# A change to a kernel

A Trainium2 kernel in raw Bass. Each change is traced through the code before it is run; then its result is given, and at the end why.

## The inputs

The reference program's inputs, by name, type and shape:

~~~text
x: float32 [2, 512, 128]
ctx_1024: float32 [2, 77, 128]
g_xattn: float32 [4]
g_ffn: float32 [4]
L0_xattn_Wq: float32 [128, 128]
L0_xattn_Wk: float32 [128, 128]
L0_xattn_Wv: float32 [128, 128]
L0_xattn_Wp: float32 [128, 128]
L0_xattn_focusing_factor: float32 []
L0_ffn_norm_weight: float32 [128]
L0_ffn_router_weight: float32 [16, 128]
L0_ffn_router_bias: float32 [16]
L0_ffn_fc1_weight: float32 [16, 512, 128]
L0_ffn_fc1_bias: float32 [16, 512]
L0_ffn_fc2_weight: float32 [16, 128, 512]
L0_ffn_fc2_bias: float32 [16, 128]
L1_xattn_Wq: float32 [128, 128]
L1_xattn_Wk: float32 [128, 128]
L1_xattn_Wv: float32 [128, 128]
L1_xattn_Wo: float32 [128, 128]
L1_xattn_pre_g: float32 [128]
L1_xattn_pre_b: float32 [128]
L1_xattn_ln_g: float32 [128]
L1_xattn_ln_b: float32 [128]
L1_ffn_Wq: float32 [128, 128]
L1_ffn_bq: float32 [128]
L1_ffn_Wk: float32 [128, 128]
L1_ffn_bk: float32 [128]
L1_ffn_Wv: float32 [128, 128]
L1_ffn_bv: float32 [128]
L1_ffn_Wo: float32 [128, 128]
L1_ffn_bo: float32 [128]
L1_ffn_Wg: float32 [128, 8]
L1_ffn_bg: float32 [8]
L1_ffn_W1: float32 [8, 128, 512]
L1_ffn_b1: float32 [8, 512]
L1_ffn_W2: float32 [8, 512, 128]
L1_ffn_b2: float32 [8, 128]
L1_ffn_g1: float32 [128]
L1_ffn_be1: float32 [128]
L1_ffn_g2: float32 [128]
L1_ffn_be2: float32 [128]
L2_xattn_W_q: float32 [128, 128]
L2_xattn_W_k: float32 [128, 128]
L2_xattn_W_v: float32 [128, 128]
L2_xattn_W_o: float32 [128, 128]
L2_xattn_b_o: float32 [128]
L2_ffn_router_w: float32 [128, 9]
L2_ffn_router_b: float32 [9]
L2_ffn_w1: float32 [8, 128, 512]
L2_ffn_w2: float32 [8, 512, 128]
L3_xattn_ln_gamma: float32 [128]
L3_xattn_ln_beta: float32 [128]
L3_xattn_w_q: float32 [128, 1024]
L3_xattn_w_kv: float32 [128, 2048]
L3_xattn_w_out: float32 [1024, 128]
L3_xattn_b_out: float32 [128]
L3_xattn_gate: float32 [1]
L3_ffn_w_router: float32 [128, 8]
L3_ffn_w1: float32 [8, 128, 512]
L3_ffn_b1: float32 [8, 512]
L3_ffn_w2: float32 [8, 512, 128]
L3_ffn_b2: float32 [8, 128]
~~~

## The kernel

This version passes the check below. Parts that the changes do not touch are left out, as marked.

~~~python
from contextlib import ExitStack
import numpy as np
import concourse.bass as bass
from concourse import mybir
F32 = mybir.dt.float32
BF16 = mybir.dt.bfloat16
U32 = mybir.dt.uint32
ALU = mybir.AluOpType
ACT = mybir.ActivationFunctionType
AX = mybir.AxisListType
P = 128
D = 128
B = 2
N = 512
T = B * N
NT = T // P
HT = NT // B
C = 77
F = 512
FC = F // P
SLOTS = 64
E0 = 16
E = 8
PAIRS = E0 // 2
KEEP = 5
EPS = 1e-5
RING = 6
# ... lines 28 to 30 left out
CROSS_KEPT = 12000
UNITS0, QUERIES0, VW0 = {1: 0, 2: NT, 3: 3 * NT}, {1: 0, 2: B, 3: 2 * B}, {1: 0, 2: B, 3: 3 * B}
UPW = 2 * F + FC
BLOCKS = 15
ALL = B * BLOCKS
# ... lines 36 to 42 stand in the diff
           ("L3x_wq", 1024), ("L3x_wk", 1024), ("L3x_wv", 1024), ("L3x_wout", 1024), ("L3f_router", E),
           ("pre_g", 1), ("pre_b", 1), ("L3_gamma", 1), ("L3_beta", 1),
           ("bq", 1), ("bqR", 1), ("bk", 1), ("bkR", 1)]
R_PARTS = [("g_xattn", 4), ("g_ffn", 4), ("gate", 1), ("focus", 1), ("norm_weight", D), ("ln_g", D), ("ln_b", D),
# ... lines 47 to 53 stand in the diff
    for name, n in parts:
        out[name] = (at, n)
        at += n
    return out, at
W_AT, W_COLS = columns(W_PARTS)
# ... lines 59 to 61 left out
C_FIRST = C_AT["cos"][0]
def shape_constants():
    c = np.zeros((P, C_COLS), np.float32)
    def put(name, a):
        at, n = C_AT[name]
        c[0:a.shape[0], at:at + n] = a
    p = np.arange(P)
    put("ident", np.eye(P))
    put("mask16", p[:, None] // 8 == np.arange(16)[None])
    put("mask8", p[:, None] // 16 == np.arange(8)[None])
    put("mask2", p[:, None] // 64 == np.arange(2)[None])
    put("blocks", p[:, None] // 8 == p[None] // 8)
    put("order8", np.tile(7 - np.arange(8), (P, 1)))
    put("order9", np.tile(8 - np.arange(9), (P, 1)))
    inv = 1.0 / 10000.0 ** (np.arange(0, 8, 2, dtype=np.float32) / np.float32(8))
    freqs = np.arange(N, dtype=np.float32)[:, None] * inv.astype(np.float32)[None]
    emb = np.concatenate([freqs, freqs], -1).astype(np.float32)
    sign = np.where(np.arange(8) < 4, -1.0, 1.0)
    put("cos", np.repeat(np.cos(emb).T, 16, 0))
    put("sin", np.repeat((np.sin(emb) * sign).T, 16, 0))
    put("iota", np.tile(1 + np.arange(SLOTS), (P, 1)))
    sel = np.zeros((E0, PAIRS, P))
# ... lines 84 to 89 stand in the diff
        return np.ascontiguousarray(bits).view(np.float32)
    put("tri", halves(p[:, None] < p[None]))
    put("ones16", halves(np.ones((P, P), bool)))
    put("base8", np.tile(P * np.arange(E), (P, 1)))
    put("over8", np.tile(P * (E - 1) - P * np.arange(E), (P, 1)))
    put("later", np.tile(np.arange(LATER), (P, 1)))
    put("spare", BLOCKS * P + P * np.arange(HT)[None] + p[:, None])
    return c
def build(nc, wpack, rpack, cpack, ones_in, ctx_rows, x_in, up0, up, b_l0, b2_l1, b2_l3, scratch, rows, out):
    with ExitStack() as ctx:
        def sb(name, shape, dt=F32):
            return ctx.enter_context(nc.sbuf_tensor(name, shape, dt))
        sems = {}
        def sem(name):
            if name not in sems:
                sems[name] = ctx.enter_context(nc.semaphore(name))
            return sems[name]
        Wt = sb("Wt", [P, W_COLS])
# ... lines 108 to 114 stand in the diff
        XH = sb("XH", [P, NT, D])
        HTR = sb("HTR", [P, T])
        Y = sb("Y", [P, NT, D])
        YT = sb("YT", [P, T])
        ACC = sb("ACC", [P, NT, D])
# ... lines 120 to 128 left out
        OT = sb("OT", [P, N])
        GL = sb("GL", [P, NT, 16])
        GM = sb("GM", [P, NT, 16])
        GR = sb("GR", [P, NT, 16])
        GC = sb("GC", [P, NT, 16])
# ... lines 134 to 136 left out
        COMBT = sb("COMBT", [16, T])
        TMP = sb("TMP", [P, N])
        TMP2 = sb("TMP2", [P, N])
        RK = sb("RK", [P, N])
        RG = sb("RG", [P, N])
        SM = sb("SM", [P, 64])
        BIG = sb("BIG", [P, 22528])
        PS = ctx.enter_context(nc.psum_tensor("PS", [P, 8, 512], F32))
        def w(name, a=0, b=None):
            at, n = W_AT[name]
            return Wt[:, at + a:at + (n if b is None else b)]
# ... lines 148 to 150 left out
        def c(name, rows=P):
            at, n = C_AT[name]
            return Ct[0:rows, at:at + n]
        ident = c("ident")
        big_at = [0]
        def big(rows, cols, dt=F32):
            n = cols if dt == F32 else (cols + 1) // 2
            a = BIG[0:rows, big_at[0]:big_at[0] + n]
            big_at[0] += n
            assert big_at[0] <= 22528, big_at[0]
            return a if dt == F32 else a.bitcast(dt)
        big_at[0] = 0
        KF = big(C, B * D).rearrange("p (b d) -> p b d", b=B)
        FT = [[big(rows, n) for _ in range(2)] for rows, n in ((C, B * D), (P, N), (P, N))]
        VA = big(C, B * (D + 2)).rearrange("p (b d) -> p b d", b=B)
        KVM = big(P, B * (D + 16)).rearrange("p (b d) -> p b d", b=B)
# ... lines 167 to 177 stand in the diff
        WP = big(P, NT * 48, BF16).rearrange("p (t i e) -> p t i e", t=NT, i=3)
        XET = YT
        GSL = big(P, PAIRS)
        HST = [XH[:, n * HT:n * HT + HT, :] for n in range(B)]
        YP = big(P, PAIRS * 3 * D, BF16).rearrange("p (q i d) -> p q i d", q=PAIRS, i=3)
        def cross_buffers(at, tiles_at, k, heads, chunks):
            units = heads // 8
            big_at[0] = at
            vt = [big(P, B * units * UW).rearrange("p (b u w) -> p b u w", b=B, u=units) for _ in range(2 if k == 3 else 1)]
            raw = [big(P, chunks * B * C).rearrange("p (c b k) -> p c b k", c=chunks, b=B) for _ in range(2)]
# ... lines 188 to 190 left out
            kt = big(P, B * heads * C).rearrange("p (b h k) -> p b h k", b=B, h=heads)
            vw = big(P, B * units * UW).rearrange("p (b u i d) -> p b u i d", b=B, u=units, i=UB)
            if k == 1:
                big_at[0] = 0
            sc = [big(P, UW) for _ in range(4)]
            pt = [big(P, UW) for _ in range(3)]
# ... lines 197 to 199 left out
            qc = big(P, chunks * T).rearrange("p (b c n) -> p b c n", b=B, c=chunks)
            return dict(vt=vt, raw=raw, kt=kt, vw=vw, sc=sc, pt=pt, qc=qc)
        CROSS = {1: cross_buffers(16592, 0, 1, 8, 1), 2: cross_buffers(FC * N * 2, 0, 2, 16, 1),
                 3: cross_buffers(FC * N * 2, 0, 3, 16, 8)}
        big_at[0] = 0
        QS = big(75, 16 * T, BF16).rearrange("p (h t) -> p h t", h=16)
        KS = big(75, 16 * T, BF16).rearrange("p (h t) -> p h t", h=16)
        VS = big(P, NT * 16 * 32).rearrange("p (t h d) -> p t h d", t=NT, h=16)
        flat_acc = ACC[:, :, :].rearrange("p t d -> p (t d)")
        PIE = [RINGW[:, j, 0:512].bitcast(BF16) for j in range(6)]
        PR = [a[:, n * N:(n + 1) * N] for a in (YT[:, :], flat_acc) for n in (0, 1)] + [big(P, N) for _ in range(4)]
        TURNED = [RG[:, :], RK[:, :]]
        flat_y = Y[:, :, :].rearrange("p t d -> p (t d)")
        PARTS = [[RG[:, :], flat_y[:, 0:N], flat_y[:, N:2 * N]], [RK[:, :], YT[:, 0:N], YT[:, N:2 * N]]]
        def high(a):
            return a.bitcast(BF16).rearrange("p (n i) -> p n i", i=2)[:, :, 1]
        def big_from(at, rows, cols):
            big_at[0] = at
            return big(rows, cols)
        big_at[0] = 1024
        XT = [big(P, FC * P) for _ in range(2)]
        HBLK = [big(P, FC * P).rearrange("p (c s) -> p c s", c=FC) for _ in range(2)]
# ... lines 222 to 230 left out
        class Route:
            def __init__(self, b):
# ... lines 233 to 243 left out
                self.hot = [GS[:, half(b), 0:E + 1], GL[:, half(b), 0:E + 1]]
# ... lines 245 to 247 left out
        MTS = sb("MTS", [12, 2, N], BF16)
        MT = [MTS[:, i, :] for i in range(2)]
        FS = sb("FS", [P, 3, 12])
        MPB = sb("MPB", [P, HT, 3, 4], BF16)
        def bc(ap, n, axis):
            a = ap.unsqueeze(axis)
            shape = list(a.shape)
            shape[axis] = n
            return a.to_broadcast(shape)
        def half(b):
            return slice(HT * b, HT * b + HT)
        def cols(b):
            return slice(N * b, N * b + N)
# ... lines 261 to 307 left out
            def do(self, ins):
                ins.then_inc(self.s, 1)
                self.n += 1
                self.eng.wait_ge(self.s, self.n)
# ... lines 312 to 322 left out
        def _(sp):
# ... lines 324 to 328 left out
            sp.dma_start(B0[:, :], b_l0).then_inc(sem("rest_loaded"), 16)
# ... lines 330 to 333 left out
            def load_experts(lo, hi):
                for n in range(lo, hi):
                    if n >= RING:
                        sp.wait_ge(sem("expert_used"), n - RING + 1)
                    sp.dma_start(RINGW[:, n % RING, :], up0[n] if n < E0 else up[n - E0]).then_inc(sem(f"expert_loaded{n % RING}"), 16)
# ... lines 339 to 342 left out
            def spill(b, which):
                blocks = scratch[which].rearrange("(i j p) t -> i j p t", i=3, j=3)
                for n in range(3):
# ... lines 346 to 349 left out
                    sp.dma_start(to[:, :, cols(b)].rearrange("r p t -> p r t"), src).then_inc(sem(f"spilled{b}_{which}"), 16)
            def stack(b, which, heads, signal):
                rows = scratch[which].rearrange("(r h) t -> r h t", h=16)
                for lo, hi in ((0, 64), (64, 72)):
                    sp.dma_start((QS, KS)[which][lo:hi, heads, cols(b)], rows[lo:hi, heads, cols(b)]).then_inc(sem(signal), 16)
# ... lines 355 to 367 left out
            for g in range(8):
                sp.wait_ge(sem("max_rows"), g + 1)
                b, h0 = g // 4, 4 * (g % 4)
                sp.dma_start(QS[72:75, h0:h0 + 4, cols(b)], MT[g % 2]).then_inc(sem(f"max_stacked{g % 2}"), 16)
# ... lines 372 to 375 left out
            def load_block(n):
# ... lines 377 to 386 left out
                else:
                    sp.wait_ge(sem("expert_used"), E0)
                r = E0 + n
                sp.dma_start(RINGW[:, r % RING, :], src).then_inc(sem(f"expert_loaded{r % RING}"), 16)
            def load_rows(k, b):
# ... lines 392 to 396 left out
                for n, (lo, hi) in enumerate(((0, 4), (4, 8), (8, BLOCKS))):
                    src = rows[b][lo * P:hi * P, :].rearrange("(n p) d -> p n d", p=P)
                    sp.dma_start(rows_in(k, lo, hi), src).then_inc(sem(f"rows_loaded{b}_{n}"), 16)
# ... lines 400 to 421 left out
        def _(pool):
# ... lines 423 to 454 left out
            def cross_setup(k, heads, chunks):
                x = CROSS[k]
                for ch in range(chunks):
# ... lines 458 to 460 left out
                    pool.wait_ge(sem("x_kv_raw"), (k - 1) + ch // 3 + 1)
# ... lines 462 to 471 left out
            def cross_units(k, heads):
# ... lines 473 to 475 left out
                for u in range(NT * heads // 8):
# ... lines 477 to 484 left out
                    nc.gpsimd.tensor_tensor(s, s, bc(REC[:, u % 4, :], C, 2), ALU.mult).then_inc(sem("x_p_normed"), 1)
# ... lines 486 to 576 left out
        def _(act):
            st = Steps(act, sem("act_step"))
            inputs_ready(act)
            nc.scalar.activation(IDB[:, :], ident, ACT.Copy).then_inc(sem("idb_ready"), 1)
# ... lines 581 to 583 left out
            def transposed(b, dst, scale=None, bias=None, bank=None):
                turns[0] += 1
                act.wait_ge(sem("tp_done"), turns[0])
                src = PS[:, 6 + b if bank is None else bank, :]
                if scale is None:
                    ins = nc.scalar.activation(dst[:, cols(b)], src, ACT.Copy)
                else:
                    ins = nc.scalar.activation(dst[:, cols(b)], src, ACT.Identity, bias=bias, scale=scale)
                ins.then_inc(sem("tr_ready"), 1)
            def cross_raw(k, r, chunks):
# ... lines 594 to 599 left out
                ins.then_inc(sem("x_kv_raw"), 1)
# ... lines 601 to 607 left out
            def cross_tiles(k, heads, chunks, scale, turn_in):
# ... lines 609 to 623 left out
                for s in range(units + 3):
                    if k == 3 and 2 * HT <= s < units - 1:
                        unit_query(s + 1)
                    if s < units:
# ... lines 628 to 632 left out
                        for h in range(4, 8):
                            e = a[:, h * C:(h + 1) * C]
                            raw = e if k == 1 else PS[:, 2 * (s % 2) + 1, (h - 4) * C:(h - 3) * C]
                            ins = nc.scalar.activation(e, raw, ACT.Exp, bias=NTOP[:, s % 2, h:h + 1],
# ... lines 637 to 653 left out
                    if k > 1 and s == HALF_STEP + 2:
                        transposed(0, HTR)
                    if k > 1 and s == ROUTE_AT:
                        half_exp(k, 0)
            def half_exp(k, b):
                act.wait_ge(sem("router_shifted"), 1 + route(k, b) + 1)
                n = routed(k)
                nc.scalar.activation(GM[:, half(b), 0:n], GL[:, half(b), 0:n], ACT.Exp).then_inc(sem("router_exp"), 1)
            def focus_ln(fi, rows, groups):
                t1, t2 = FT[fi]
                act.wait_ge(sem("focus_abs"), fi + 1)
                nc.scalar.activation(t1, t2, ACT.Ln, bias=SM[0:rows, 63:64]).then_inc(sem("focus_ln"), 1)
            def focus_exp(fi, rows, groups):
                t1, t2 = FT[fi]
                act.wait_ge(sem("focus_max"), fi + 1)
                for g in range(groups):
                    ins = nc.scalar.activation(t2[:, g * D:(g + 1) * D], t1[:, g * D:(g + 1) * D], ACT.Exp,
                                               bias=FS[0:rows, fi, 4 + g:5 + g], accum_out=FS[0:rows, fi, 8 + g:9 + g])
                ins.then_inc(sem("focus_exp"), 1)
            for b in range(B):
                transposed(b, HTR)
# ... lines 675 to 679 left out
                transposed(b, QT)
            for b in range(B):
                transposed(b, YT)
            rest_ready(act)
# ... lines 684 to 690 stand in the diff
                nc.scalar.activation(GM[:, :, 0:n], GL[:, :, 0:n], ACT.Exp).then_inc(sem("router_exp"), 1)
            act.wait_ge(sem("ctx_turned"), 1)
            nc.scalar.activation(CTXN[:, :], PS[:, 5, 0:B * C], ACT.Identity, bias=w("pre_b"), scale=w("pre_g"))\
                .then_inc(sem("ctxn_ready"), 1)
            router_exp(0, E0)
            cross_raw(1, 0, 1)
            for n in range(2):
                act.wait_ge(sem("gathered"), n + 1)
                nc.scalar.activation(XET[:, cols(n)], PS[:, 4 + n, :], ACT.Copy).then_inc(sem("gathered_ready"), 1)
# ... lines 700 to 703 left out
            for q in range(PAIRS):
# ... lines 705 to 707 left out
                for j in range(2):
                    for ch in range(FC):
                        at = ch * P + j * SLOTS
                        bias = RINGW[:, (2 * q + j) % RING, 2 * F + ch:2 * F + ch + 1]
                        ins = nc.scalar.activation(HST[q % 2][:, ch, j * SLOTS:(j + 1) * SLOTS],
                                                   PS[:, q % 2, at:at + SLOTS], ACT.Gelu, bias=bias)
# ... lines 714 to 718 left out
            slots_out(PAIRS - 1)
            def blocks(k, func):
# ... lines 721 to 725 left out
                if k > 1:
                    transposed(1, HTR)
                    half_exp(k, 1)
                rows_out(0)
                for n in range(ALL):
# ... lines 731 to 733 left out
                    else:
                        for ch in range(FC):
                            ins = nc.scalar.activation(HBLK[n % 2][:, ch, :], PS[:, 1 + n % 2, ch * P:(ch + 1) * P], func,
                                                       bias=RINGW[:, ring_slot(base + n), 2 * F + ch:2 * F + ch + 1])
# ... lines 738 to 741 left out
                    if k == 1 and n - 1 == TURN_AT:
                        transposed(1, HTR)
                    if k == 1 and n - 1 == LOGITS_AT:
                        half_exp(k, 1)
                    if k in GATED and n - 1 in COMB_AT:
                        b = COMB_AT.index(n - 1)
                        act.wait_ge(sem("comb_turned"), GATED[k] + b + 1)
                        nc.scalar.activation(COMBT[0:E, cols(b)], PS[0:E, 5, :], ACT.Copy).then_inc(sem("combt_ready"), 1)
# ... lines 750 to 757 left out
            cross_tiles(1, 8, 1, 1.0 / np.sqrt(128.0), lambda b: transposed(b, HTR, w("pre_g"), w("pre_b"), bank=6))
# ... lines 759 to 762 left out
            for b in range(B):
                transposed(b, HTR)
                if b == 0:
                    for b2 in range(B):
                        clear = VS[:, half(b2), :, :].rearrange("p t h d -> p t (h d)")
                        nc.scalar.activation(clear, bc(c("cos"), HT, 1), ACT.Copy, scale=0.0).then_inc(sem("v_cleared"), 1)
                    for n in range(6):
                        act.wait_ge(sem("parted"), n + 1)
                        nc.scalar.activation(PIE[n][:, cols(0)], high(PARTS[n // 3][n % 3]), ACT.Copy).then_inc(sem("packed"), 1)
# ... lines 772 to 782 left out
            for g in range(8):
                for i in range(16):
# ... lines 785 to 788 left out
                    nc.scalar.activation(PR[idx % 8], PS[:, 4 + idx % 2, :], ACT.Exp, scale=1.0 / np.sqrt(8.0))\
# ... lines 790 to 808 left out
        def _(dve):
# ... lines 810 to 824 left out
            def ln_apply(b, src, earlier=0):
                dve.wait_ge(sem("ln_rstd"), norms[0] - earlier)
# ... lines 827 to 836 left out
            def keep_largest(dst, val, rows, groups, n, order, keep):
# ... lines 838 to 858 left out
                return v.scalar_tensor_tensor(out=dst, in0=R.rearrange("p i g -> p g i"), scalar=keep - 0.5, in1=val,
                                              op0=ALU.is_lt, op1=ALU.mult)
# ... lines 861 to 926 left out
            for b in range(B):
# ... lines 928 to 931 left out
                st.do(v.scalar_tensor_tensor(out=KVM[:, b, 0:D], in0=PS[:, 2 + b, 0:D], scalar=1.0 / N,
# ... lines 933 to 937 left out
            for b in range(B):
# ... lines 939 to 943 left out
                v.tensor_tensor(Y[:, half(b), :].rearrange("p t (h i) -> p t h i", i=8),
                                y[:, :, 0:D].rearrange("p t (h i) -> p t h i", i=8), bc(z, 8, 3), ALU.mult)\
# ... lines 946 to 950 left out
                add_to_x(b, tiles(4 + b), 0)
                ln_stats(b, X)
            for b in range(B):
                st.do(ln_apply(b, X, B - 1 - b))
# ... lines 955 to 966 stand in the diff
                dve.wait_ge(sem("router_exp"), k + 1)
                st.do(v.tensor_reduce(G1[:, :], GM[:, :, 0:n], AX.X, ALU.add))
                st.do(v.reciprocal(G1[:, :], G1[:, :]))
# ... lines 970 to 994 stand in the diff
            st.do(v.reciprocal(G2[:, :], G2[:, :]))
            st.do(v.tensor_tensor(GS[:, :, :], GS[:, :, :], bc(G2[:, :], E0, 2), ALU.mult))
            split3([WP[:, :, i, :] for i in range(3)], GS[:, :, :], GM[:, :, :]).then_inc(sem("shares_ready"), 1)
            st.settle("shares_ready")
            dve.wait_ge(sem("shares_gathered"), 1)
            both = TMP[:, 0:6 * PAIRS].rearrange("p (q i j) -> p q i j", q=PAIRS, j=2)
            own = c("mask2").unsqueeze(1).unsqueeze(1).to_broadcast([P, PAIRS, 3, 2])
            gathered = PS[:, 7, 0:6 * PAIRS].rearrange("p (q i j) -> p q i j", q=PAIRS, j=2)
            st.do(v.tensor_tensor(both, gathered, own, ALU.mult))
            st.do(v.tensor_reduce(GSL[:, :], both.rearrange("p q i j -> p q (i j)"), AX.X, ALU.add))
            for q in range(PAIRS):
# ... lines 1006 to 1018 left out
            def cross_tiles(k, heads, tail, before):
# ... lines 1020 to 1022 left out
                for s in range(units + 6):
# ... lines 1024 to 1027 left out
                    if s < units:
# ... lines 1029 to 1038 left out
                        v.tensor_tensor(a[:, 0], raw[:, 0], bc(ntop[:, 0], C, 2), ALU.add).then_inc(sem("x_s_shifted"), 1)
                        st.settle("x_s_shifted")
                    if 1 <= s <= units:
# ... lines 1042 to 1049 left out
                        if k > 1 and u < OWN_NORMS:
                            dve.wait_ge(sem("x_sum_ready"), UNITS0[k] + u + 1)
                            v.tensor_tensor(a, a, bc(REC[:, u % 4, :], C, 2), ALU.mult).then_inc(sem("x_p_normed"), 1)
# ... lines 1053 to 1077 left out
            def route_shift(k, b):
                n = routed(k)
                gl, top = GL[:, half(b), 0:n], G1[:, half(b)]
                dve.wait_ge(sem("logits_done"), route(k, b) + 1)
                src = PS[:, route_bank(k, b), 0:HT * 16].rearrange("p (t e) -> p t e", t=HT)[:, :, 0:n]
                if k < 3:
                    st.do(v.tensor_tensor(gl, src, bc({1: r("bg"), 2: r("L2_router_b")}[k], HT, 1), ALU.add))
                    src = gl
                st.do(v.tensor_reduce(top, src, AX.X, ALU.max))
                v.tensor_tensor(gl, src, bc(top, n, 2), ALU.subtract).then_inc(sem("router_shifted"), 1)
                st.settle("router_shifted")
            def route_picks(k, b):
                ro, n = ROUTE[b], routed(k)
                gc, gm, gr = (a[:, half(b), 0:n] for a in (GC, GM, GR))
# ... lines 1092 to 1109 left out
            def route_gates(k, b):
# ... lines 1111 to 1119 left out
                if k in GATED:
                    st.do(v.tensor_tensor(gc, gm, ro.both, ALU.mult))
                    v.tensor_tensor(gc, gc, bc(scale, n, 2), ALU.mult).then_inc(sem("gates_dense"), 1)
# ... lines 1123 to 1210 left out
            for b in range(B):
# ... lines 1212 to 1216 left out
                    st.do(v.scalar_tensor_tensor(out=TMP[:, :], in0=PS[:, n, :], scalar=w(names[0]), in1=c("cos"),
                                                 op0=ALU.add, op1=ALU.mult))
                    st.do(v.scalar_tensor_tensor(out=TMP2[:, :], in0=PS[:, n + 1, :], scalar=w(names[1]), in1=c("sin"),
                                                 op0=ALU.add, op1=ALU.mult))
# ... lines 1221 to 1236 left out
                v.tensor_tensor(VS[:, half(b), :, 0:8], PS[:, 4 + b, :].rearrange("p (t h i) -> p t h i", t=HT, i=8),
                                bc(r("bv"), HT, 1).rearrange("p t (h i) -> p t h i", i=8), ALU.add).then_inc(sem("v_ready"), 1)
# ... lines 1239 to 1247 left out
            def heads_out(g):
# ... lines 1249 to 1253 left out
                v.tensor_tensor(Y[:, half(b), 32 * g4:32 * g4 + 32].rearrange("p t (j i) -> p t j i", i=8),
                                o[:, :, :, 0:8], bc(rec, 8, 3), ALU.mult).then_inc(sem("heads_ready"), 1)
# ... lines 1256 to 1329 left out
        def _(pe):
            mm, tp = nc.tensor.matmul, nc.tensor.transpose
# ... lines 1332 to 1343 left out
            def cross_kv(k, r, chunks, wk, wv, keys):
                lo, hi = 3 * r, min(3 * r + 3, chunks)
                if r:
                    pe.wait_ge(sem("x_kv_raw"), (k - 1) + r)
# ... lines 1348 to 1352 left out
            def cross_vw(k, n, units, wo):
                x = CROSS[k]
                b, u = n // units, n % units
                if n == 0:
                    pe.wait_ge(sem("x_kv_masked"), (k - 1) + 1)
                    pe.wait_ge(sem("x_kv_raw"), (k - 1) + (1 if k < 3 else 3))
# ... lines 1359 to 1475 left out
            def blocks(k, m, norms, next_m=None, next_norm=None):
                base = ALL * (k - 1)
                def rows_turn(g):
                    b, at = g // 4, group_of(g)
                    if at.start in (0, 4, 8):
                        pe.wait_ge(sem(f"rows_loaded{b}_{at.start // 4}"), 16 * k)
# ... lines 1482 to 1486 left out
                def first(n):
# ... lines 1488 to 1493 left out
                    for ch in range(FC):
                        ins = mm(PS[:, 1 + n % 2, ch * P:(ch + 1) * P], RINGW[:, ring_slot(base + n), ch * P:(ch + 1) * P],
                                 XT[g % 2][:, (i % 4) * P:(i % 4 + 1) * P], start=True, stop=True)
                    ins.then_inc(sem("block_hidden"), 1)
                def second(n):
# ... lines 1499 to 1501 left out
                    for ch in range(FC):
                        ins = mm(PS[:, 3 + n % 2, 0:D], HBLK[n % 2][:, ch, :],
# ... lines 1504 to 1517 left out
                for n in range(ALL):
# ... lines 1519 to 1530 left out
                    if k in GATED and n in COMB_AT:
# ... lines 1532 to 1535 left out
                        for t in range(HT):
                            ins = tp(PS[0:E, 5, t * P:(t + 1) * P], GC[:, HT * b + t, 0:E], ident)
                        ins.then_inc(sem("comb_turned"), 1)
                    if k in GATED and n - 2 in COMB_AT:
                        b = COMB_AT.index(n - 2)
                        pe.wait_ge(sem("combt_ready"), GATED[k] + b + 1)
                        for t in range(HT):
                            ins = mm(PS[:, 5, t * D:(t + 1) * D], COMBT[0:E, (HT * b + t) * P:(HT * b + t + 1) * P],
                                     B2[:, 0 if k == 1 else 1, :], start=True, stop=True)
                        ins.then_inc(sem("moe_bias"), 1)
                    if k < 3:
                        chunks = 1 if k == 1 else 8
                        for j in range((chunks + 2) // 3):
                            if n == PREPARE_AT[k] + 2 * j:
# ... lines 1550 to 1552 left out
                                cross_kv(k + 1, j, chunks, w(wk), w(wv), w("ctxT"))
# ... lines 1554 to 1559 left out
            for b in range(B):
                ct = w("ctxT")[:, b * C:(b + 1) * C]
                mm(PS[0:C, 0, b * D:(b + 1) * D], ct, w("L0_WkT"), start=True, stop=True)
                ins = mm(PS[0:C, 1, b * D:(b + 1) * D], ct, w("L0_WvT"), start=True, stop=True)
# ... lines 1564 to 1566 left out
            for b in range(B):
                turned(0, b)
                for j in range(HT):
                    ins = mm(PS[:, 4 + b, j * P:(j + 1) * P], tile_of(HTR, b, j), w("L0_WqT"), start=True, stop=True)
                ins.then_inc(sem("l0_q"), 1)
            pe.wait_ge(sem("l0_k_ready"), 1)
            for b in range(B):
                mm(PS[:, 2 + b, 0:D + 1], KF[:, b, :], VA[:, b, 0:D + 1], start=True, stop=True).then_inc(sem("l0_sums"), 1)
            for b in range(B):
                turn(1, b, QF, "qf_ready", b + 1)
            for b in range(B):
                turned(1, b)
                pe.wait_ge(sem("l0_state_ready"), 2)
                for j in range(HT):
                    ins = mm(PS[:, 2 * b + j // 2, (j % 2) * 256:(j % 2) * 256 + D + 16], tile_of(QT, b, j), KVM[:, b, :],
# ... lines 1582 to 1585 left out
            for b in range(B):
                turned(2, b)
                for j in range(HT):
                    ins = mm(PS[:, 4 + b, j * P:(j + 1) * P], tile_of(YT, b, j), w("L0_WpT"), start=True, stop=True)
                ins.then_inc(sem("l0_o"), 1)
            rest_ready(pe)
            for b in range(B):
# ... lines 1593 to 1602 stand in the diff
                ins = tp(PS[:, 5, b * C:(b + 1) * C], CTXH[:, b, :], ident[0:C, 0:C])
# ... lines 1604 to 1612 stand in the diff
                pe.wait_ge(sem("slots_ready"), t + 1)
                for n in range(2):
                    for i in range(3):
                        ins = mm(PS[:, 4 + n, :], XP[:, t, i, :], S0[:, t, cols(n)], start=(t == 0 and i == 0),
                                 stop=(t == NT - 1 and i == 2))
# ... lines 1618 to 1621 left out
            def slots_turn(q):
                if q >= 2:
                    pe.wait_ge(sem("slots_turned_ready"), q - 1)
                for t in range(NT):
                    ins = tp(PS[:, 4 + q % 2, :].bitcast(BF16)[:, t * P:(t + 1) * P], S0[:, t, q * P:(q + 1) * P], IDB[:, :])
                ins.then_inc(sem("slots_turned"), 1)
            def hidden0(q):
                for j in range(2):
                    n = 2 * q + j
                    expert_ready(pe, n)
                    for ch in range(FC):
                        at = ch * P + j * SLOTS
                        ins = mm(PS[:, q % 2, at:at + SLOTS], RINGW[:, n % RING, ch * P:(ch + 1) * P],
                                 XET[:, n * SLOTS:(n + 1) * SLOTS], start=True, stop=True)
                ins.then_inc(sem("l0_hidden"), 1)
            def second0(q):
# ... lines 1638 to 1641 left out
                sel = c("pairsel", E0)[:, q * P:(q + 1) * P]
                mm(PS[:, y, 0:D], sel, B0[:, 0:D], start=True, stop=False)
                for ch in range(FC):
                    for j in range(2):
                        n = 2 * q + j
                        ins = mm(PS[64 * j:64 * j + 64, y, 0:D], HST[q % 2][:, ch, j * SLOTS:(j + 1) * SLOTS],
                                 RINGW[:, n % RING, F + ch * D:F + (ch + 1) * D], start=False, stop=(ch == FC - 1))
                ins.then_inc(sem("expert_used"), 2)
            def gather_shares():
                pe.wait_ge(sem("shares_ready"), 1)
                pe.wait_ge(sem("x_kv_raw"), 1)
                for q in range(PAIRS):
                    for t in range(NT):
                        ins = mm(PS[:, 7, 6 * q:6 * q + 6], S0[:, t, q * P:(q + 1) * P], WP[:, t, :, 2 * q:2 * q + 2],
# ... lines 1656 to 1658 left out
            for q in range(PAIRS):
                if q + 1 < PAIRS:
# ... lines 1661 to 1667 left out
                if 0 <= q - VALUES_AT < B:
                    cross_vw(1, q - VALUES_AT, 1, ident)
            pe.wait_ge(sem("yp_ready"), PAIRS)
            pe.wait_ge(sem("slots_turned_ready"), PAIRS)
            for t in range(NT):
                for q in range(PAIRS):
                    for i in range(3):
                        ins = mm(PS[:, 4 + t // HT, (t % HT) * D:(t % HT + 1) * D], S0T[:, q, t * P:(t + 1) * P],
                                 YP[:, q, i, :], start=(q == 0 and i == 0), stop=(q == PAIRS - 1 and i == 2))
# ... lines 1677 to 1679 left out
            for b in range(B):
                turn(5, b, XH, "xh_ready", 4 + b + 1)
                turned(5, b)
                for j in range(HT):
                    ins = mm(PS[:, b, j * D:(j + 1) * D], tile_of(YT, b, j), w("L1x_Wo"), start=True, stop=True)
                ins.then_inc(sem("l1_wo"), 1)
            def keep_busy(bank, n):
                for _ in range(n):
                    mm(PS[:, bank, 0:N // 2], ident, c("cos")[:, 0:N // 2], start=True, stop=True)
            for b in range(B):
                turn(6, b, XH, "xh_ready", 6 + b + 1)
                turned(6, b)
                for which, names in enumerate((("L1f_Wq", "L1f_WqR"), ("L1f_Wk", "L1f_WkR"))):
                    if b and which:
                        pe.wait_ge(sem("parted"), 3)
                    for n, name in enumerate(names):
                        ins = mm(PS[:, QK_BANKS[b][which] + n, :], w(name), HTR[:, cols(b)], start=True, stop=True)
                    ins.then_inc(sem("qk_done"), 1)
                for j in range(HT):
                    ins = mm(PS[:, 4 + b, j * D:(j + 1) * D], tile_of(HTR, b, j), w("L1f_Wv"), start=True, stop=True)
# ... lines 1700 to 1702 left out
            def max_scores(g, un):
# ... lines 1704 to 1715 left out
                for x in range(2):
                    q0 = N * b + (2 * (un % 2) + x) * P
                    ins = mm(PS[:, 2 * (i % 2) + x, :], QS[0:72, h, q0:q0 + P], KS[0:72, h, cols(b)], start=True, stop=True)
                ins.then_inc(sem("max_scores"), 1)
            def turn_max(g):
# ... lines 1721 to 1725 left out
                for t in range(HT):
                    ins = tp(PS[0:12, 7, 0:256].bitcast(BF16)[:, t * P:(t + 1) * P],
                             MPB[:, t, :, :].rearrange("p i h -> p (i h)"), IDB[:, :])
                ins.then_inc(sem("max_turned"), 1)
            def attend(g, p):
# ... lines 1731 to 1737 left out
                for i in (2 * p, 2 * p + 1):
# ... lines 1739 to 1742 left out
                    k0 = N * b + (i // 4) * P
                    mm(PS[:, 4 + idx % 2, :], KS[0:75, h, k0:k0 + P], QS[0:75, h, cols(b)], start=True, stop=True)\
                        .then_inc(sem("scores"), 1)
            def values(g, kt):
# ... lines 1747 to 1750 left out
                for j in range(4):
                    idx = 16 * g + 4 * kt + j
                    ins = mm(PS[32 * j:32 * j + 32, 6, :], VS[:, HT * b + kt, 4 * (g % 4) + j, :], PR[idx % 8],
                             start=(kt == 0), stop=(kt == 3))
                ins.then_inc(sem("pv_done"), 1)
            def turn_heads(g):
# ... lines 1757 to 1760 left out
                for t in range(HT):
                    ins = tp(PS[:, 7, t * P:(t + 1) * P], OT[:, t * P:(t + 1) * P], ident)
                ins.then_inc(sem("heads_turned"), 1)
            def attention_out(b):
                turned(7, b)
                for j in range(HT):
                    ins = mm(PS[:, 5 * b, j * D:(j + 1) * D], tile_of(HTR, b, j), w("L1f_Wo"), start=True, stop=True)
# ... lines 1768 to 1807 left out
def kernel(**inputs):
    import concourse.bacc as bacc
    from concourse.bass_utils import run_bass_kernel_spmd as run
    a = {n: np.asarray(x) for n, x in inputs.items()}
    turn = np.array([8 * (i // 8) + (i % 8 + 4) % 8 for i in range(D)])
    order = np.array([8 * (i % 16) + i // 16 for i in range(D)])
    def chunked(m):
        return m.reshape(-1, P, m.shape[1]).transpose(1, 0, 2).reshape(P, -1)
    def col(vec):
# ... lines 1817 to 1823 stand in the diff
        "L2x_Wq": a["L2_xattn_W_q"], "L2x_Wk": a["L2_xattn_W_k"], "L2x_Wv": a["L2_xattn_W_v"], "L2x_Wo": a["L2_xattn_W_o"],
        "L2f_router": a["L2_ffn_router_w"],
        "L3x_wq": a["L3_xattn_w_q"], "L3x_wk": a["L3_xattn_w_kv"][:, :1024], "L3x_wv": a["L3_xattn_w_kv"][:, 1024:],
        "L3x_wout": chunked(a["L3_xattn_w_out"]), "L3f_router": a["L3_ffn_w_router"],
        "pre_g": col(a["L1_xattn_pre_g"]), "pre_b": col(a["L1_xattn_pre_b"]),
# ... lines 1829 to 1831 left out
        "ctxT": a["ctx_1024"].reshape(B * C, D).T,
# ... lines 1833 to 1840 left out
    def experts(w1, w2, b1):
        n = w1.shape[0]
        second = w2.reshape(n, FC, P, D).transpose(0, 2, 1, 3).reshape(n, P, FC * D)
        return np.concatenate([w1, second, b1.reshape(n, FC, P).transpose(0, 2, 1)], 2)
    arrays = {
        "wpack": np.concatenate([parts[n] for n, _ in W_PARTS], 1),
        "rpack": np.concatenate([rows[n] for n, _ in R_PARTS])[None],
        "cpack": shape_constants(),
        "ones": np.full((3, 16 * T // 2), 0x3F803F80, np.uint32).view(np.float32),
        "ctx_rows": a["ctx_1024"].transpose(1, 0, 2),
        "x": a["x"].reshape(NT, P, D).transpose(1, 0, 2),
        "up0": experts(a["L0_ffn_fc1_weight"].transpose(0, 2, 1), a["L0_ffn_fc2_weight"].transpose(0, 2, 1),
                       a["L0_ffn_fc1_bias"]),
# ... lines 1854 to 1860 stand in the diff
    arrays = {n: np.ascontiguousarray(x) for n, x in arrays.items()}
    t = {n: nc.dram_tensor(n, x.shape, F32, kind="ExternalInput").ap() for n, x in arrays.items()}
    out = nc.dram_tensor("out", (P, NT, D), F32, kind="ExternalOutput").ap()
    scratch = nc.dram_tensor("scratch", (2, 72 * 16, T), BF16).ap()
    rows = [nc.dram_tensor(f"rows{b}", (ROWS, D), F32).ap() for b in range(B)]
    build(nc, t["wpack"], t["rpack"], t["cpack"], t["ones"], t["ctx_rows"], t["x"], t["up0"], t["up"], t["b_l0"],
          t["b2_l1"], t["b2_l3"], scratch, rows, out)
    r = run(nc, [arrays], core_ids=[0])
    return r.results[0]["out"].transpose(1, 0, 2).reshape(B, N, D)
~~~

## The check

Each version is built for the chip and then run in the instruction-level simulator with its race detector on. The run must end, and the outputs must be finite and agree with the reference within bounds. A version can fail by a data race, a semaphore race, a deadlock, NaN or inf, wrong values, a read of memory that it has not written, or a refusal by the build. The simulator fills memory that was never written with NaN and refuses most reads of bytes that still belong to an earlier tile.

## Change 1, to the kernel above

~~~diff
--- before.py
+++ after.py
@@ -36,7 +36,7 @@
 LATER = BLOCKS - E
 ROWS = BLOCKS * P + N
 NEG = -3.0e38
-W_PARTS = [("ctxT", B * C), ("L0_WqT", D), ("L0_WkT", D), ("L0_WvT", D), ("L0_WpT", D), ("L0_routerT", E0),
+W_PARTS = [("ctxT", B * C), ("L0_WqT", D), ("L0_WkT", D), ("L0_WvT", D), ("L0_WpT", D), ("L0_routerT", 32), ("router_b", 1),
            ("L1x_Wq", D), ("L1x_Wk", D), ("L1x_Wv", D), ("L1x_Wo", D),
            ("L1f_Wq", D), ("L1f_WqR", D), ("L1f_Wk", D), ("L1f_WkR", D), ("L1f_Wv", D), ("L1f_Wo", D),
            ("L1f_Wg", E), ("L2x_Wq", D), ("L2x_Wk", D), ("L2x_Wv", D), ("L2x_Wo", D), ("L2f_router", E + 1),
@@ -47,7 +47,7 @@
            ("bv", D), ("bo", D), ("g1", D), ("be1", D), ("g2", D), ("be2", D), ("bg", E),
            ("L2_bo", D), ("L2_router_b", E + 1), ("b_out", D)]
 C_PARTS = [("ident", P), ("mask16", 16), ("mask8", 8), ("mask2", 2), ("blocks", D), ("order8", 8), ("order9", 9),
-           ("cos", N), ("sin", N), ("iota", SLOTS), ("pairsel", PAIRS * P),
+           ("cos", N), ("sin", N), ("iota", SLOTS), ("pairsel", PAIRS * P), ("earlier", P), ("same", P),
            ("tri", P // 2), ("ones16", P // 2), ("base8", E), ("over8", E), ("later", 7), ("spare", HT)]
 def columns(parts):
     at, out = 0, {}
@@ -84,6 +84,9 @@
     for pair in range(PAIRS):
         for m in range(P):
             sel[2 * pair + m // SLOTS, pair, m] = 1
+    same = p[:, None] % 32 == p[None] % 32
+    put("same", same)
+    put("earlier", same & (p[:, None] // 32 < p[None] // 32))
     put("pairsel", sel.reshape(E0, PAIRS * P))
     def halves(m):
         bits = np.where(m, 0x3F80, 0).astype(np.uint16)
@@ -108,7 +111,7 @@
         Rt = sb("Rt", [P, R_COLS])
         Ct = sb("Ct", [P, C_COLS])
         CX = sb("CX", [C, B, D])
-        B0 = sb("B0", [E0, D + 1])
+        B0 = sb("B0", [E0, D])
         B2 = sb("B2", [E, 2, D])
         RINGW = sb("RINGW", [P, RING, UPW])
         X = sb("X", [P, NT, D])
@@ -167,11 +170,12 @@
         QF = big(P, T).rearrange("p (t d) -> p t d", t=NT)
         QT = big(P, T)
         big_at[0] = 0
-        LG = big(E0, T)
-        LW = big(E0, T)
-        CUM = big(E0, T)
-        ONESR = big(E0, T)
+        LG, LW, ONESR = (big(P, T // 4) for _ in range(3))
+        OVER, EVEN, OVERC, EVENC = (big(P, T // 4) for _ in range(4))
+        TOP = big(P, SLOTS)
+        TOPS = big(E0, 4 * SLOTS)
         M8 = big(E0, 8)
+        BOUND, TOTALS = big(P, 1), big(P, 2)
         S0 = big(P, NT * T, BF16).rearrange("p (t s) -> p t s", t=NT)
         S0T = big(P, PAIRS * T, BF16).rearrange("p (q t) -> p q t", q=PAIRS)
         XP = big(P, NT * 3 * D, BF16).rearrange("p (t i d) -> p t i d", t=NT, i=3)
@@ -684,7 +688,8 @@
             for b in range(B):
                 transposed(b, HTR)
                 act.wait_ge(sem("l0_logits"), b + 1)
-                nc.scalar.activation(LG[:, cols(b)], PS[0:E0, b, :], ACT.Identity, bias=B0[:, D:D + 1])\
+                quads = slice(64 * b, 64 * b + 64)
+                nc.scalar.activation(LG[quads, :], PS[quads, b, 0:T // 4], ACT.Identity, bias=w("router_b")[quads, :])\
                     .then_inc(sem("l0_logits_ready"), 1)
             def router_exp(k, n):
                 act.wait_ge(sem("router_shifted"), k + 1)
@@ -955,12 +960,9 @@
                 v.tensor_tensor(XH[:, half(b), :], XH[:, half(b), :], bc(r("norm_weight"), HT, 1), ALU.mult)\
                     .then_inc(sem("xn_ready"), 1)
                 st.settle("xn_ready")
-            def router(k, n, src, bias):
+            def router(k, n, src):
                 gl = GL[:, :, 0:n]
-                if bias is None:
-                    st.do(v.tensor_copy(gl, src))
-                else:
-                    st.do(v.tensor_tensor(gl, src, bc(bias, NT, 1), ALU.add))
+                st.do(v.tensor_copy(GL.rearrange("p (q h) e -> p q h e", h=2), src))
                 st.do(v.tensor_reduce(G1[:, :], gl, AX.X, ALU.max))
                 v.tensor_tensor(gl, gl, bc(G1[:, :], n, 2), ALU.subtract).then_inc(sem("router_shifted"), 1)
                 st.settle("router_shifted")
@@ -970,25 +972,47 @@
                 st.do(v.tensor_tensor(GR[:, :, 0:n], GM[:, :, 0:n], bc(G1[:, :], n, 2), ALU.mult))
             rest_ready(dve)
             st.do(v.memset(ONESR[:, :], 1.0))
+            st.do(v.memset(BOUND[:, :], 0.0))
             dve.wait_ge(sem("l0_logits_ready"), 2)
             src = LG
             for n in range(SLOTS // 8):
-                st.do(v.max(M8[:, :], src))
-                st.do(v.match_replace(LW, M8[:, :], src, NEG))
+                top = TOP[:, 8 * n:8 * n + 8]
+                st.do(v.max(top, src))
+                if n < SLOTS // 8 - 1:
+                    st.do(v.match_replace(LW, top, src, NEG))
                 src = LW
-            st.do(v.tensor_tensor(LW, LW, LG, ALU.not_equal))
-            st.do(v.tensor_tensor_scan(CUM, ONESR, LW, 0.0, ALU.mult, ALU.add))
-            v.tensor_tensor(CUM, CUM, LW, ALU.mult).then_inc(sem("places_ready"), 1)
+            for q in range(4):
+                ins = v.tensor_copy(TOPS[:, q * SLOTS:(q + 1) * SLOTS], TOP[32 * q:32 * q + E0, :])
+            st.do(ins)
+            for n in range(SLOTS // 8):
+                st.do(v.max(M8[:, :], TOPS))
+                if n < SLOTS // 8 - 1:
+                    st.do(v.match_replace(TOPS, M8[:, :], TOPS, NEG))
+            for q in range(4):
+                ins = v.tensor_copy(BOUND[32 * q:32 * q + E0, :], M8[:, 7:8])
+            st.do(ins)
+            st.do(v.tensor_scalar(OVER, LG, BOUND[:, 0:1], None, ALU.is_gt))
+            st.do(v.tensor_scalar(EVEN, LG, BOUND[:, 0:1], None, ALU.is_equal))
+            st.do(v.tensor_tensor_scan(OVERC, ONESR, OVER, 0.0, ALU.mult, ALU.add))
+            st.do(v.tensor_tensor_scan(EVENC, ONESR, EVEN, 0.0, ALU.mult, ALU.add))
+            v.tensor_copy(TOTALS[:, 0:1], OVERC[:, T // 4 - 1:T // 4])
+            v.tensor_copy(TOTALS[:, 1:2], EVENC[:, T // 4 - 1:T // 4]).then_inc(sem("totals_ready"), 1)
+            dve.wait_ge(sem("totals_summed"), 1)
+            st.do(v.scalar_tensor_tensor(out=OVER, in0=OVERC, scalar=PS[:, 3, 508:509], in1=OVER, op0=ALU.add, op1=ALU.mult))
+            st.do(v.scalar_tensor_tensor(out=EVEN, in0=EVENC, scalar=PS[:, 3, 509:510], in1=EVEN, op0=ALU.add, op1=ALU.mult))
+            st.do(v.tensor_tensor(EVEN, EVEN, OVER, ALU.add))
+            v.scalar_tensor_tensor(out=LW, in0=EVEN, scalar=SLOTS + 0.5, in1=EVEN, op0=ALU.is_lt, op1=ALU.mult)\
+                .then_inc(sem("places_ready"), 1)
             st.settle("places_ready")
             dve.wait_ge(sem("places_turned"), 1)
-            places = PS[:, 3, 0:NT * E0].rearrange("p (t e) -> p t e", t=NT)
-            st.do(v.tensor_copy(GC[:, :, :], places))
+            places = PS[:, 3, 0:2 * P].rearrange("p (h q e) -> p q h e", h=2, q=4)[:, :, :, 0:E0]
+            st.do(v.tensor_copy(GC.rearrange("p (q h) e -> p q h e", h=2), places))
             for t in range(NT):
                 v.tensor_tensor(S0[:, t, :].rearrange("p (e s) -> p e s", e=E0), bc(c("iota"), E0, 1),
                                 bc(GC[:, t, :], SLOTS, 2), ALU.is_equal).then_inc(sem("slots_ready"), 1)
                 st.settle("slots_ready")
             dve.wait_ge(sem("l0_logits_turned"), 1)
-            router(0, E0, PS[:, 2, 0:NT * E0].rearrange("p (t e) -> p t e", t=NT), None)
+            router(0, E0, PS[:, 2, 0:2 * P].rearrange("p (h q e) -> p q h e", h=2, q=4)[:, :, :, 0:E0])
             st.do(v.scalar_tensor_tensor(out=GS[:, :, :], in0=GC[:, :, :], scalar=0.0, in1=GR[:, :, :], op0=ALU.is_gt, op1=ALU.mult))
             st.do(v.tensor_reduce(G2[:, :], GS[:, :, :], AX.X, ALU.add))
             st.do(v.tensor_scalar(G2[:, :], G2[:, :], 1e-37, None, ALU.max))
@@ -1593,10 +1617,13 @@
                 turn(3, b, XH, "xn_ready", b + 1)
             for b in range(B):
                 turned(3, b)
-                mm(PS[0:E0, b, :], w("L0_routerT"), HTR[:, cols(b)], start=True, stop=True).then_inc(sem("l0_logits"), 1)
+                for q in (2 * b, 2 * b + 1):
+                    ins = mm(PS[32 * q:32 * q + 32, b, 0:T // 4], w("L0_routerT"), HTR[:, q * T // 4:(q + 1) * T // 4],
+                             start=True, stop=True)
+                ins.then_inc(sem("l0_logits"), 1)
             pe.wait_ge(sem("l0_logits_ready"), 2)
-            for t in range(NT):
-                ins = tp(PS[:, 2, t * E0:(t + 1) * E0], LG[:, t * P:(t + 1) * P], ident[0:E0, 0:E0])
+            for h in range(2):
+                ins = tp(PS[:, 2, h * P:(h + 1) * P], LG[:, h * P:(h + 1) * P], ident)
             ins.then_inc(sem("l0_logits_turned"), 1)
             pe.wait_ge(sem("ctx_normed"), 1)
             for b in range(B):
@@ -1604,9 +1631,12 @@
             ins.then_inc(sem("ctx_turned"), 1)
             pe.wait_ge(sem("ctxn_ready"), 1)
             cross_kv(1, 0, 1, w("L1x_Wk"), w("L1x_Wv"), CTXN[:, :])
+            pe.wait_ge(sem("totals_ready"), 1)
+            mm(PS[:, 3, 508:510], c("earlier"), TOTALS, start=True, stop=False)
+            mm(PS[:, 3, 509:510], c("same"), TOTALS[:, 0:1], start=False, stop=True).then_inc(sem("totals_summed"), 1)
             pe.wait_ge(sem("places_ready"), 1)
-            for t in range(NT):
-                ins = tp(PS[:, 3, t * E0:(t + 1) * E0], CUM[:, t * P:(t + 1) * P], ident[0:E0, 0:E0])
+            for h in range(2):
+                ins = tp(PS[:, 3, h * P:(h + 1) * P], LW[:, h * P:(h + 1) * P], ident)
             ins.then_inc(sem("places_turned"), 1)
             pe.wait_ge(sem("xp_ready"), 1)
             for t in range(NT):
@@ -1817,7 +1847,8 @@
         return vec.reshape(-1, 1)
     parts = {
         "L0_WqT": a["L0_xattn_Wq"].T, "L0_WkT": a["L0_xattn_Wk"].T, "L0_WvT": a["L0_xattn_Wv"].T,
-        "L0_WpT": a["L0_xattn_Wp"].T, "L0_routerT": a["L0_ffn_router_weight"].T,
+        "L0_WpT": a["L0_xattn_Wp"].T, "L0_routerT": np.pad(a["L0_ffn_router_weight"].T, ((0, 0), (0, 16))),
+        "router_b": np.tile(np.pad(a["L0_ffn_router_bias"], (0, 16)), 4)[:, None],
         "L1x_Wq": a["L1_xattn_Wq"], "L1x_Wk": a["L1_xattn_Wk"], "L1x_Wv": a["L1_xattn_Wv"], "L1x_Wo": a["L1_xattn_Wo"],
         "L1f_Wq": a["L1_ffn_Wq"][:, order], "L1f_WqR": a["L1_ffn_Wq"][:, turn[order]], "L1f_Wk": a["L1_ffn_Wk"][:, order],
         "L1f_WkR": a["L1_ffn_Wk"][:, turn[order]], "L1f_Wv": a["L1_ffn_Wv"], "L1f_Wo": a["L1_ffn_Wo"], "L1f_Wg": a["L1_ffn_Wg"],
@@ -1854,7 +1885,7 @@
         "up": np.concatenate([experts(a["L1_ffn_W1"], a["L1_ffn_W2"], a["L1_ffn_b1"]),
                               experts(a["L2_ffn_w1"], a["L2_ffn_w2"], np.zeros((E, F), np.float32)),
                               experts(a["L3_ffn_w1"], a["L3_ffn_w2"], a["L3_ffn_b1"])]),
-        "b_l0": np.concatenate([a["L0_ffn_fc2_bias"], a["L0_ffn_router_bias"][:, None]], 1),
+        "b_l0": a["L0_ffn_fc2_bias"],
         "b2_l1": a["L1_ffn_b2"], "b2_l3": a["L3_ffn_b2"],
     }
     nc = bacc.Bacc("TRN2", target_bir_lowering=False, num_devices=1)
~~~

### Trace

1. Hunks in order.
- W_PARTS: `L0_routerT` goes 16→32 columns and `router_b` (1) is new. C_PARTS: `earlier` and `same` are new, 128 each.
- `shape_constants`: both masks are filled.
- B0 becomes [16,128].
- BIG: LG, LW, ONESR, OVER, EVEN, OVERC, EVENC are [128,256]. TOP, TOPS, BOUND and TOTALS are new; CUM goes.
- ACT: the logits copy runs per 64 partitions.
- DVE: `router`, selection and places are rewritten, with semaphores `totals_ready` and `totals_summed`.
- PE: four 32-wide logit matmuls, two transposes each into banks 2 and 3, and two matmuls at bank 3 columns 508:510.
- Host: padded weights, tiled bias, smaller `b_l0`.

2. Host shapes. The router weight transposed is (128,16), padded to (128,32). The bias is padded to 32, tiled to 128 and given a column axis. `b_l0` is (16,128), equal to `B0[:, :]`. `second0` reads only `B0[:, 0:D]`. Every name agrees.

3. Logits. For q=0, `PS[0:32, 0, 0:256]` takes HTR columns 0:256; q=1 takes 256:512 into partitions 32:64. For b=1, q=2 and 3 write bank 1, partitions 64:96 and 96:128, from columns 512:768 and 768:1024. These lie inside `cols(1)`, which `turned(3, 1)` covers. Outputs start at a 32-partition column tile, as in `values` with `PS[32 * j:32 * j + 32, 6, :]`. ACT reads `PS[quads, b, 0:T // 4]` after `l0_logits` reaches b+1, and that increment sits on the later matmul, which completes in order. The bias slice starts on the same partition and was loaded before `rest_ready(act)`. All 128 partitions of LG are then written; the 16 pad rows per quadrant are exactly 0.

4. Overlay of BIG. Offsets in words: LG 0, LW 256, ONESR 512, OVER 768, EVEN 1024, OVERC 1280, EVENC 1536, TOP 1792, TOPS 1856, M8 2112, BOUND 2120, TOTALS 2121, S0 2123–6219, S0T to 10315, XP to 11851, WP to 12043, GSL to 12051, YP to 13587. The early set is KF 0–256, FT to 2816, VA to 3076, KVM to 3364, QF to 4388, QT to 5412. Could `v.memset(ONESR...)` or the BOUND memset hit live FT bytes? FT feeds the focus features, which feed QF, QT, the attention output and the norm DVE has already done. KF and KVM are read by matmuls whose results DVE consumed. S0 writes come later still. The fixed `CROSS[1]` start at 16592 is clear of YP. Its low score tiles get their scores only after the layer's combine, the last reader of S0T and YP. Some buffer lines (197 to 199, 222 to 230) are left out.

5. SBUF total. Growth is 17+256 words minus one, 1088 bytes. Printed tensors: BIG 90112, RINGW 24672, Wt 6620×4=26480, Ct 2822×4=11288, Rt about 5740, CX/B0/B2 2560, six 4096-byte tensors 24576, OT 2048, four G tensors 2048, COMBT 4096, TMP to RG 8192, SM 256, MTS/FS/MPB 2288. That is about 204,356 of about 212,800 bytes. The lines at 120 and 134 are left out, so the total cannot be formed; about 8.5 KB remain for what is left out. BIG's own bound of 22528 still holds, since this set shrinks.

6. Selection. Each of eight rounds takes `top = TOP[:, 8 * n:8 * n + 8]` from LG, then LW. After n=7, TOP holds each quarter's largest 64. The copies bring partitions 32q:32q+16 to 0:16, all starting at quadrant boundaries. `st.do(ins)` waits only on the last; the VectorE queue is strict FIFO, so the fourth's completion covers the other three. The top 64 of the four lists' union is the global top 64. After eight rounds `M8[:, 7:8]` is the 64th value. It goes to the four 16-row groups; the pad rows keep the memset 0, so no NaN is read.

7. Places. OVER marks values above the bound and EVEN those equal to it. Scans over 256 give running counts with ONESR. The two TOTALS copies read columns 255; the semaphore is on the second. Does anything order PE's result with DVE? PE waits `totals_ready` 1, and DVE waits `totals_summed` 1. Nothing needs a settle between, because PE's signal already implies both copies ended.

8. Matmul direction. out[m]=Σk lhsT[k,m]·rhs[k]. `earlier[k,m]` holds for the same row modulo 32 and k//32<m//32, so 508 is the overs in earlier quarters and 509 the evens there. The second matmul adds all overs to column 509 without `first_mm`. The first set the written bits of both columns on all quadrants, so it accumulates. Column 508 never sees `last_mm`; the Trainium skill's PSUM page gives that flag no observable effect on hardware and says that hardware allows a synchronised partial-sum read.

9. Example: over counts 20,10,20,13 (63) and two ties, in quarters 1 and 3. The first tie gets place 64, the second 65. `is_lt` 64.5 keeps 64 and zeroes 65, so the lower token wins and 64 slots are filled. Overs occupy 1 to 63. Counts are small integers, exact in fp32.

10. Operand legality: `scalar=PS[:, 3, 508:509]` is a PSUM pointer scalar with both tensors in SBUF. The skill's PSUM page says pointer scalars do not count toward the one-PSUM-input limit. The SBUF inputs all start at partition 0.

11. Transposes. Half h of LG lands in bank 2 at column 128h+32q+e, for tokens 256q+128h+p, hence tile 2q+h. The source view `p q h e` cut to 0:16 matches `GL.rearrange("p (q h) e -> p q h e", h=2)`. GC uses the same map. Calling rearrange directly on the sbuf tensor is a form the library's description shows. 2×128 columns fit the bank.

12. Bank 3. DVE's reads at 508 and 509 precede `places_ready`, after which PE transposes into the bank; DVE reads after `places_turned`. Does `cross_kv(1, ...)` use bank 3? Its body is left out; `gather_shares` waits `x_kv_raw` before writing bank 7, pointing to that bank.

13. Deadlock question: the new PE wait comes after `ctx_normed` and `ctxn_ready`. ACT produces the latter before `router_exp`, and DVE reaches `totals_ready` needing only `l0_logits_ready` 2, which PE's earlier matmuls gave. No cycle forms. Two semaphores are added; the full count is not printed.

14. Weighing: no fault is established. The riskiest new access is the pair of bank 3 scalars at 508 and 509, closed by `dve.wait_ge(sem("totals_summed"), 1)` and by the start flag of the first matmul. Residual doubt is the SBUF total and unprinted overlays. The forecast is a pass.

Verdict before the run: it passes the check (chance of passing: 80 in 100).

### Result

The version passed the check. It also gave the right result on a Trainium2 chip.

## Why change 1 passed

A near version deadlocked:

~~~text
DeadlockException: Deadlock detected!
simulate(): machine quiescent with 33 timeline(s) still parked — deadlock:
  core 0 I-1189: parked on SemWait { wait: SyncWait { sync_type: semaphore, id: 154, ant_name: Some("x_kv_raw"), wait_mode: sem_ge_imm, wait_value: Some(1), wait_reg: None }, receive_overhead_ns: 35 }
  core 0 I-1869: parked on SemWait { wait: SyncWait { sync_type: semaphore, id: 180, ant_name: Some("router_shifted"), wait_mode: sem_ge_imm, wait_value: Some(1), wait_reg: None }, receive_overhead_ns: 8 }
[cut]
~~~

From that version to this one:

~~~diff
--- before.py
+++ after.py
@@ -999,6 +999,6 @@
             v.tensor_copy(TOTALS[:, 1:2], EVENC[:, T // 4 - 1:T // 4]).then_inc(sem("totals_ready"), 1)
             dve.wait_ge(sem("totals_summed"), 1)
-            st.do(v.scalar_tensor_tensor(out=OVER, in0=OVERC, scalar=PS[:, 7, 0:1], in1=OVER, op0=ALU.add, op1=ALU.mult))
-            st.do(v.scalar_tensor_tensor(out=EVEN, in0=EVENC, scalar=PS[:, 7, 1:2], in1=EVEN, op0=ALU.add, op1=ALU.mult))
+            st.do(v.scalar_tensor_tensor(out=OVER, in0=OVERC, scalar=PS[:, 3, 508:509], in1=OVER, op0=ALU.add, op1=ALU.mult))
+            st.do(v.scalar_tensor_tensor(out=EVEN, in0=EVENC, scalar=PS[:, 3, 509:510], in1=EVEN, op0=ALU.add, op1=ALU.mult))
             st.do(v.tensor_tensor(EVEN, EVEN, OVER, ALU.add))
             v.scalar_tensor_tensor(out=LW, in0=EVEN, scalar=SLOTS + 0.5, in1=EVEN, op0=ALU.is_lt, op1=ALU.mult)\
@@ -1632,8 +1632,7 @@
             pe.wait_ge(sem("ctxn_ready"), 1)
             cross_kv(1, 0, 1, w("L1x_Wk"), w("L1x_Wv"), CTXN[:, :])
-            pe.wait_ge(sem("x_kv_raw"), 1)
             pe.wait_ge(sem("totals_ready"), 1)
-            mm(PS[:, 7, 0:2], c("earlier"), TOTALS, start=True, stop=False)
-            mm(PS[:, 7, 1:2], c("same"), TOTALS[:, 0:1], start=False, stop=True).then_inc(sem("totals_summed"), 1)
+            mm(PS[:, 3, 508:510], c("earlier"), TOTALS, start=True, stop=False)
+            mm(PS[:, 3, 509:510], c("same"), TOTALS[:, 0:1], start=False, stop=True).then_inc(sem("totals_summed"), 1)
             pe.wait_ge(sem("places_ready"), 1)
             for h in range(2):
~~~

The delicate point is where the two totals matmuls go. Here they write `PS[:, 3, 508:510]` straight after `pe.wait_ge(sem("totals_ready"), 1)`, so they wait for nothing that ACT does after `router_exp(0, E0)`.

The near version wrote `PS[:, 7, 0:2]`, with `pe.wait_ge(sem("x_kv_raw"), 1)` in front. ACT calls `cross_raw(1, 0, 1)`, which signals `x_kv_raw`, only after `router_exp(0, E0)`. That call waits for `router_shifted`, and DVE signals it inside `router(0, E0, ...)`, after `dve.wait_ge(sem("totals_summed"), 1)`. PE gives `totals_summed` only past its `x_kv_raw` wait, so the ring PE, ACT, DVE closes. The message prints `x_kv_raw` at 1 (I-1189) and `router_shifted` at 1 (I-1869, likely ACT). Pool also waits for `x_kv_raw` at 1 in `cross_setup`, and its code stands before ACT's while PE's stands after, so the lower number I-1189 is likely Pool's wait. The PE wait is then in the cut part, as the DVE wait is; both follow from the code. The deciding rule, that each engine meets its waits in program order, comes from the code and the message.

Bank 3 is safe because DVE reads both scalars before `places_ready`, PE transposes into columns 0:256 only after it, and DVE reads those after `places_turned`. The matmul with `start=False` adds onto column 509 because the first one set its written bit, by the skill's PSUM page.

The trace in hindsight. The forecast was right. Step 13 decided it: the PE wait on `totals_ready` sits after `ctxn_ready`, which ACT gives before `router_exp`.

Step 13 is false in "needing only `l0_logits_ready` 2, which PE's earlier matmuls gave". ACT gives that signal, on the `LG[quads, :]` activations, after PE's `l0_logits`; DVE also passes `rest_ready(dve)` first. No cycle follows from either.

Recounted and right: BIG offsets to 13587, 6620 and 2822 columns, 204,356 bytes, 1088 bytes of growth.

Step 12 inferred the bank of `cross_kv` from `gather_shares`. Steps 4 and 5 rested on left-out buffer lines. The pass settles space, overlays, the semaphore count and bank 3 for the simulator; the separate chip run gave the right result.

To carry over. When a matmul is put into the middle of an existing cross-engine exchange, follow each wait in front of it through the signalling engine's program order, and check that this signal does not itself need the matmul's result. A PSUM bank whose release comes later in that chain cannot hold it if the matmul has to wait for that release.
